# A change to a kernel

A Trainium2 kernel in raw Bass. Each change is traced through the code before it is run; then its result is given, and at the end why.

## The inputs

From the reference program:

~~~python
kernel_name = 'mk_dlrm_tower_d1_rec_r8_d7e81d'
~~~

The reference program's inputs, by name, type and shape:

~~~text
dense_ctx: float32 [512, 16]
ids: int32 [512, 32]
tbl_0: float32 [1000, 256]
tbl_1: float32 [1000, 256]
tbl_2: float32 [1250, 256]
tbl_3: float32 [12500, 256]
tbl_4: float32 [1000, 256]
tbl_5: float32 [1000, 256]
tbl_6: float32 [1000, 256]
tbl_7: float32 [1000, 256]
tbl_8: float32 [1250, 256]
tbl_9: float32 [1250, 256]
tbl_10: float32 [12500, 256]
tbl_11: float32 [1250, 256]
tbl_12: float32 [1000, 256]
tbl_13: float32 [1000, 256]
tbl_14: float32 [12500, 256]
tbl_15: float32 [12500, 256]
tbl_16: float32 [1000, 256]
tbl_17: float32 [12500, 256]
tbl_18: float32 [12500, 256]
tbl_19: float32 [1000, 256]
tbl_20: float32 [1250, 256]
tbl_21: float32 [12500, 256]
tbl_22: float32 [1250, 256]
tbl_23: float32 [12500, 256]
tbl_24: float32 [1250, 256]
tbl_25: float32 [1000, 256]
tbl_26: float32 [1000, 256]
tbl_27: float32 [1250, 256]
tbl_28: float32 [1250, 256]
tbl_29: float32 [1000, 256]
tbl_30: float32 [1250, 256]
tbl_31: float32 [1250, 256]
W_top1: float32 [512, 512]
b_top1: float32 [512]
W_top2: float32 [512, 256]
b_top2: float32 [256]
W_top3: float32 [256, 1]
~~~

## The kernel

This version passes the check below. Lines that stand in the diff are not repeated here, as marked.

~~~python
from contextlib import ExitStack
import concourse.bass as bass
from concourse import mybir
F32 = mybir.dt.float32
F32R = mybir.dt.float32r
I32 = mybir.dt.int32
ALU = mybir.AluOpType
ACT = mybir.ActivationFunctionType
P = 128
QUAD = 32
def table_bases(rows):
    bases, at = [], 0
    for r in rows:
        bases.append(at)
        at += r
    return bases
def dlrm_tower(nc, ids, row_base, tables, ids_small, small_tables, small_rows, spread, dense_t, identity,
               w1_pairs, w1_dense, b1, w2, b2, w3, out):
    FPG, SMALL = P // QUAD, ids_small.shape[0]
    GPF = ids.shape[2]
    F = FPG * GPF + SMALL
    D = tables.shape[1]
    BATCH = ids_small.shape[1]
    H1 = w1_pairs.shape[2]
    H2 = w2.shape[1]
    ND = dense_t.shape[0]
    SPT = P // F
    TPQ, TPG = 4, QUAD // SPT
    GPC, TPC = P // QUAD, P // SPT
    QPG, QPC = TPG // TPQ, TPC // TPQ
    STEPS = GPC * GPF
    PARTS = GPF + 1
    SMALL_AT = 3
    CHUNKS = BATCH // P
    GROUPS = CHUNKS * GPC
    KD = D // P
    JJ = F // FPG
    N1, N2 = H1 // P, H2 // P
# ... lines 39 to 45 stand in the diff
    L1_STEP, L2_STEP, L3_STEP = 8, 24, 27
    L1_PACE = 5
    L1_MATMULS = N1 * (JJ + 1)
    EARLY_STEP = GPF * (EARLY_QUADS // QPG + 1) + 1
# ... lines 50 to 58 stand in the diff
        def psum(name, shape):
            return ctx.enter_context(nc.psum_tensor(name, shape, F32))
        def sem(name):
            return ctx.enter_context(nc.semaphore(name))
        ids_sb = sb("ids_sb", [P, GROUPS, GPF], I32)
        base_sb = sb("base_sb", [P, GPF])
        idx = sb("idx", [P, (GROUPS + GPC) * GPF], I32)
        idx_now = sb("idx_now", [P, STEPS], I32)
        ids_small_sb = sb("ids_small_sb", [SMALL, BATCH], I32)
        ids_small_r = sb("ids_small_r", [SMALL, BATCH], F32R)
        spread_sb = sb("spread_sb", [SMALL, SMALL, VP])
        spread_r = sb("spread_r", [SMALL, SMALL, VP], F32R)
# ... lines 71 to 76 stand in the diff
        looked_up = sb("looked_up", [P, KD, SMALL, BATCH])
        ident = sb("ident", [P, P])
        rows = sb("rows", [P, STEPS, D])
        hi_lo = sb("hi_lo", [P, 2, KD, 2, QUAD * F], F32R)
        hi_hi = sb("hi_hi", [P, 2, TPQ, P])
        sums = sb("sums", [P, TPC, P])
        pairs = sb("pairs", [P, JJ, P])
        w1_sb = sb("w1_sb", [P, JJ, H1])
        w1d_sb = sb("w1d_sb", [ND, H1])
        dense_sb = sb("dense_sb", [ND, BATCH])
        b1_sb = sb("b1_sb", [P, N1])
        w2_sb = sb("w2_sb", [P, N1, H2])
        b2_sb = sb("b2_sb", [P, N2])
        w3_sb = sb("w3_sb", [P, N2])
# ... lines 91 to 102 stand in the diff
        weights_in = sem("weights_in")
        idx_made = sem("idx_made")
        idx_ready = sem("idx_ready")
        small_ids_ready = sem("small_ids_ready")
        ids_spread = sem("ids_spread")
        ids_all_ready = sem("ids_all_ready")
        small_rounded = sem("small_rounded")
        small_split = sem("small_split")
        small_used = sem("small_used")
        looked_act = sem("looked_act")
        looked_dve = sem("looked_dve")
        row_in = [sem(f"row_in{s}") for s in range(STEPS)]
        turned_ready = sem("turned_ready")
        parts_rounded = sem("parts_rounded")
        parts_split = sem("parts_split")
        quads_multiplied = sem("quads_multiplied")
        quads_copied = sem("quads_copied")
        quads_summed = sem("quads_summed")
        moved_act = sem("moved_act")
        moved_dve = sem("moved_dve")
        p1_done = sem("p1_done")
        h1_ready = sem("h1_ready")
        p2_done = sem("p2_done")
        h2_ready = sem("h2_ready")
        p3_done = sem("p3_done")
        y_ready = sem("y_ready")
        out_done = sem("out_done")
        SUM_START, MUL_START = 2, 2 * QPG
        WEIGHT_DMAS = 7
        block = ctx.enter_context(nc.Block())
        def move_pairs(copy, part, blocks):
            t0, t1 = ((0, EARLY_QUADS * TPQ), (EARLY_QUADS * TPQ, TPC))[part // 2]
            half = len(blocks) // 2
            blocks = (blocks[:half], blocks[half:], blocks)[part]
            for m in blocks:
                g, q = m // (P // QUAD), m % (P // QUAD)
                src = sums[QUAD * g:QUAD * (g + 1), t0:t1, QUAD * g + JJ * q:QUAD * g + JJ * (q + 1)]
                dst = pairs[QUAD * q:QUAD * (q + 1), :, SPT * t0 + g:SPT * t1:SPT].rearrange("p j t -> p t j")
                last = copy(dst, src)
            return last
        def gathered_part(g, j, which):
            part = hi_lo[:, g % 2, :, which, :].rearrange("p k (b f) -> p k b f", f=F)
            return part[:, :, :, j * FPG:(j + 1) * FPG]
# ... lines 146 to 169 stand in the diff
                        sp.wait_ge(small_in[n], 16 * k)
                    pieces = slice(n * (VC // LOADS), (n + 1) * (VC // LOADS))
# ... lines 172 to 177 stand in the diff
        @block.gpsimd
        def _(pool):
            with pool.Fori(0, CHUNKS) as c:
                for s in range(STEPS):
                    if s % GPF == 0:
                        pool.wait_ge(idx_ready, c * GPC + s // GPF + 1)
                        nc.gpsimd.nop(nofuse=True)
                    pool.indirect_dma_start(rows[:, s, :], None, tables,
                                            bass.IndirectOffsetOnAxis(idx_now[:, s:s + 1], 0)).then_inc(row_in[s], 16)
        @block.tensor
# ... lines 188 to 201 stand in the diff
                    pe.wait_ge(parts_split, (c * GPC + g + 1) * PARTS)
                if t % TPQ == 0:
                    pe.wait_ge(quads_summed, c * QPC + QPG * g + t // TPQ + 1)
                cols = slice(t * P, (t + 1) * P)
                for kd in range(KD):
                    last = nc.tensor.matmul(gram[:, t // TPQ, t % TPQ, :, :], hi_lo[:, g % 2, kd, 0, cols],
# ... lines 208 to 229 stand in the diff
                    cols = slice(n * P, (n + 1) * P)
                    if k == 0:
                        nc.tensor.matmul(p1[:, n, :], w1d_sb[:, cols], dense_sb[:, bass.ds(c * P, P)],
                                         start=True, stop=False)
                        continue
                    last = nc.tensor.matmul(p1[:, n, :], w1_sb[:, k - 1, cols], pairs[:, k - 1, :],
                                            start=False, stop=(k == JJ))
                    if m == L1_MATMULS - 1:
                        last.then_inc(p1_done, 1)
# ... lines 239 to 266 stand in the diff
                        second_layer(c - 1, s - L2_STEP)
                    if not first and s == L3_STEP:
# ... lines 269 to 285 stand in the diff
            with pe.Fori(1, CHUNKS) as c:
                chunk(c, False)
            c = CHUNKS - 1
            for t in range(TPG):
                multiply(c, GPC - 1, t)
            for _ in range(FILLERS):
                nc.tensor.matmul(turned[:, 0, 0:2, :].rearrange("p a b -> p (a b)"), hi_lo[:, 0, 0, 0, 0:P],
                                 hi_lo[:, 0, 0, 0, 0:2 * P], start=True, stop=True)
            pe.wait_ge(moved_act, c * MOVES + MOVES)
            pe.wait_ge(moved_dve, c * MOVES + MOVES)
            for n in range(N1):
                cols = slice(n * P, (n + 1) * P)
                nc.tensor.matmul(last_p1(n), w1d_sb[:, cols], dense_sb[:, c * P:(c + 1) * P], start=True, stop=False)
                for k in range(JJ):
                    last = nc.tensor.matmul(last_p1(n), w1_sb[:, k, cols], pairs[:, k, :],
                                            start=False, stop=(k == JJ - 1))
                last.then_inc(p1_done, 1)
            pe.wait_ge(y_ready, c + 1)
            for k in range(N1):
                pe.wait_ge(h1_ready, c + k + 1)
                for n in range(N2):
                    last = nc.tensor.matmul(last_p2(n), w2_sb[:, k, n * P:(n + 1) * P], h1[:, k, :],
                                            start=(k == 0), stop=(k == N1 - 1))
                    if k == N1 - 1:
                        last.then_inc(p2_done, 1)
            for k in range(N2):
                pe.wait_ge(h2_ready, c + k + 1)
                last = nc.tensor.matmul(last_p3, w3_sb[:, k:k + 1], h2[:, k, :], start=(k == 0), stop=(k == N2 - 1))
            last.then_inc(p3_done, 1)
        @block.scalar
        def _(act):
            def copy(dst, src):
                return nc.scalar.activation(dst, src, ACT.Copy)
            def round_gather(c, s):
                g, j = s // GPF, s % GPF
                if j == 0:
                    act.wait_ge(quads_multiplied, c * QPC + QPG * (g + 1))
                act.wait_ge(turned_ready, c * STEPS + s + 1)
                copy(gathered_part(g, j, 0), turned_rows(s)).then_inc(parts_rounded, 1)
            def round_small(c, g):
                copy(small_part(g, 0), looked_rows(c, g)).then_inc(parts_rounded, 1)
            def copy_quad(c, q):
                act.wait_ge(quads_summed, c * QPC + q + 1)
                act.wait_ge(quads_multiplied, c * QPC + (MUL_START + q + 1))
                copy(hi_hi[:, q % 2, :, :], gram[:, q % 2, :, 0, :]).then_inc(quads_copied, 1)
            def move(c, part):
                if part == 0:
                    act.wait_ge(p1_done, c + 1)
                act.wait_ge(quads_summed, c * QPC + (SUM_START + (EARLY_QUADS, QPC)[part // 2]))
                move_pairs(copy, part, range(0, ACT_BLOCKS)).then_inc(moved_act, 1)
            def finish_h1(c):
                act.wait_ge(weights_in, 16 * WEIGHT_DMAS)
                act.wait_ge(p1_done, c + 2)
                for n in range(N1):
                    last = nc.scalar.activation(h1[:, n, :], p1[:, n, :], ACT.Relu, bias=b1_sb[:, n:n + 1])
                last.then_inc(h1_ready, 1)
# ... lines 342 to 364 stand in the diff
                        if g:
# ... lines 366 to 372 stand in the diff
                    if s == H1_STEP and not first:
                        finish_h1(c - 1)
# ... lines 375 to 399 stand in the diff
            copy_quad(CHUNKS - 1, QPC - 2)
            copy_quad(CHUNKS - 1, QPC - 1)
# ... lines 402 to 415 stand in the diff
                nc.vector.tensor_copy(idx_now[:, g * GPF:(g + 1) * GPF],
                                      idx[:, bass.ds(c * STEPS + (STEPS + g * GPF), GPF)]).then_inc(idx_ready, 1)
            def sum_quad(c, q, first):
                if not first and q == 0:
                    dve.wait_ge(moved_act, c * MOVES - 1)
                if not first and q == EARLY_QUADS:
                    dve.wait_ge(moved_act, c * MOVES)
                dve.wait_ge(quads_copied, c * QPC + q + 1)
                nc.vector.scalar_tensor_tensor(out=sums[:, q * TPQ:(q + 1) * TPQ, :], in0=hi_hi[:, q % 2, :, :],
                                               scalar=0.5, in1=gram[:, q % 2, :, 1, :], op0=ALU.mult,
                                               op1=ALU.add).then_inc(quads_summed, 1)
            def move(c, part):
                if part == 0:
                    dve.wait_ge(p1_done, c + 1)
                dve.wait_ge(quads_summed, c * QPC + (SUM_START + (EARLY_QUADS, QPC)[part // 2]))
                move_pairs(nc.vector.tensor_copy, part, range(ACT_BLOCKS, BLOCKS)).then_inc(moved_dve, 1)
            def finish_h2(c):
# ... lines 433 to 462 stand in the diff
                        if g:
# ... lines 464 to 471 stand in the diff
                        move(c - 1, 2)
                    if s == H2_STEP and not first:
                        finish_h2(c - 1)
                    if EARLY_STEP <= s < EARLY_STEP + 2:
# ... lines 476 to 481 stand in the diff
            dve.wait_ge(ids_in, 16)
            dve.wait_ge(base_in, 16)
            nc.vector.tensor_tensor(idx_now[:, 0:GPF], ids_sb[:, 0, :], base_sb[:, :], ALU.add).then_inc(idx_ready, 1)
            nc.vector.tensor_tensor(idx[:, 0:GROUPS * GPF].rearrange("p (g j) -> p g j", j=GPF), ids_sb[:, :, :],
                                    base_sb[:, None, :].broadcast_to([P, GROUPS, GPF]), ALU.add).then_inc(idx_made, 1)
            dve.wait_ge(small_ids_in, 48)
            nc.vector.tensor_copy(ids_small_r[:, :], ids_small_sb[:, :]).then_inc(small_ids_ready, 1)
# ... lines 489 to 506 stand in the diff
            sum_quad(CHUNKS - 1, QPC - 2, False)
            sum_quad(CHUNKS - 1, QPC - 1, False)
            move(CHUNKS - 1, 2)
            c = CHUNKS - 1
            for n in range(N1):
                dve.wait_ge(p1_done, c + n + 2)
                nc.vector.tensor_scalar(h1[:, n, :], last_p1(n), b1_sb[:, n:n + 1], 0.0, ALU.add,
                                        ALU.max).then_inc(h1_ready, 1)
            for n in range(N2):
                dve.wait_ge(p2_done, c + n + 1)
                nc.vector.tensor_scalar(h2[:, n, :], last_p2(n), b2_sb[:, n:n + 1], 0.0, ALU.add,
                                        ALU.max).then_inc(h2_ready, 1)
            dve.wait_ge(p3_done, c + 1)
            nc.vector.tensor_copy(y[:, c * P:], last_p3).then_inc(y_ready, 1)
def kernel(**inputs):
    import numpy as np
    import concourse.bacc as bacc
    from concourse.bass_utils import run_bass_kernel_spmd
    n_small, pieces = 4, 8
    ids = np.asarray(inputs["ids"])
    batch, fields = ids.shape
    tables = [np.asarray(inputs[f"tbl_{f}"]) for f in range(fields)]
    w1, w2, w3 = (np.asarray(inputs[f"W_top{n}"]) for n in (1, 2, 3))
    n_pairs = fields * (fields - 1) // 2
    by_size = sorted(range(fields), key=lambda f: len(tables[f]))
    small = sorted(by_size[:n_small])
    gathered = [f for f in range(fields) if f not in small]
    at = np.array(gathered + small)
    v = len(tables[small[0]])
    assert all(len(tables[f]) == v for f in small) and v % pieces == 0 and v // pieces <= P
    per_gather = P // QUAD
    ids_gathered = ids[:, gathered].reshape(batch // QUAD, QUAD, -1, per_gather).transpose(3, 1, 0, 2)
    base = np.array(table_bases([len(tables[f]) for f in gathered]), np.float32)
    i, j = np.meshgrid(at, at, indexing="ij")
    a, b = np.minimum(i, j), np.maximum(i, j)
    row = np.where(i == j, n_pairs, a * fields - a * (a + 1) // 2 + b - a - 1)
    padded = np.concatenate([w1[:n_pairs], np.zeros((1, w1.shape[1]), w1.dtype)])
    order = row.reshape(fields, P // QUAD, -1).transpose(1, 0, 2).reshape(P, -1)
    arrays = {
        "ids": np.ascontiguousarray(ids_gathered.reshape(P, batch // QUAD, -1)),
        "row_base": np.repeat(base.reshape(-1, per_gather).T, QUAD, axis=0),
        "tables": np.concatenate([tables[f] for f in gathered]),
        "ids_small": np.ascontiguousarray(ids[:, small].T),
        "small_tables": np.stack([tables[f] for f in small]).reshape(n_small, v // pieces, pieces, -1),
        "small_rows": np.arange(v, dtype=np.float32).reshape(-1, pieces),
        "spread": np.repeat(np.eye(n_small, dtype=np.float32)[:, :, None], v // pieces, axis=2),
        "dense_t": np.ascontiguousarray(np.asarray(inputs["dense_ctx"]).T),
        "identity": np.eye(P, dtype=np.float32),
        "w1_pairs": padded[order],
        "w1_dense": w1[n_pairs:],
        "b1": np.ascontiguousarray(np.asarray(inputs["b_top1"]).reshape(-1, P).T),
        "w2": w2,
        "b2": np.ascontiguousarray(np.asarray(inputs["b_top2"]).reshape(-1, P).T),
        "w3": np.ascontiguousarray(w3[:, 0].reshape(-1, P).T),
    }
    nc = bacc.Bacc("TRN2", target_bir_lowering=False, num_devices=1)
    args = [nc.dram_tensor(name, a.shape, mybir.dt.from_np(a.dtype), kind="ExternalInput").ap()
            for name, a in arrays.items()]
    out = nc.dram_tensor("out", (1, batch), F32, kind="ExternalOutput").ap()
    dlrm_tower(nc, *args, out)
    result = run_bass_kernel_spmd(nc, [arrays], core_ids=[0]).results[0]["out"]
    return result.reshape(-1, 1)
~~~

## The check

Each version is built for the chip and then run in the instruction-level simulator with its race detector on. The run must end, and the outputs must be finite and agree with the reference within bounds. A version can fail by a data race, a semaphore race, a deadlock, NaN or inf, wrong values, a read of memory that it has not written, or a refusal by the build. The simulator fills memory that was never written with NaN and refuses most reads of bytes that still belong to an earlier tile. The race detector takes semaphore waits and drains, with what follows from them, as order. Queue order serves between TensorE's matmuls and transposes, except in the row-tile case below; on another engine it does not order a compute instruction's write after an earlier compute instruction's read, whatever the distance. It also counts as data races, when nothing orders them, two engines on one PSUM bank and 32-partition quadrant, reads included; two matmuls from different row tiles of one tiling mode into one bank and quadrant; and two Pool instructions in which different Q7 cores both read or both write the same 16 partitions, the cores being counted from each operand's start partition. A wait on an engine's compute instruction covers its earlier compute instructions. Most reads of SBUF or PSUM bytes last written under another tensor's name are refused, padding included.

## Change 1, to the kernel above

~~~diff
--- before.py
+++ after.py
@@ -39,7 +39,10 @@
     VP, VC = small_rows.shape
     LOADS = 4
     HOT_SLOTS = 4
-    LOOKUP_LAG = 2
+    EARLY_GROUPS = 2
+    GATHER_LAG = 2
+    BANKS = 3
+    BANK = [s % BANKS for s in range(STEPS - 1)] + [1]
     EARLY_QUADS = 4
     TILES_AT = ([], [0, 1], [2], [3], [4, 5], [6, 7], [])
     QUAD_AT = (4, 6)
@@ -50,9 +53,11 @@
     LATE_STEP = GPF - 1
     H1_STEP, H2_STEP, Y_STEP = L2_STEP - 1, L2_STEP + N2 - 1, L3_STEP
     FILLERS = 16
+    WARM_UP = 14
     BLOCKS, ACT_BLOCKS = 16, 6
     MOVES = 3
     assert D == 2 * P and F == QUAD and H1 == 4 * P and L1_STEP + 2 * L1_MATMULS // L1_PACE < L2_STEP
+    assert STEPS % BANKS == 1
     with ExitStack() as ctx:
         def sb(name, shape, dt=F32):
             return ctx.enter_context(nc.sbuf_tensor(name, shape, dt))
@@ -71,6 +76,8 @@
         small_rows_sb = sb("small_rows_sb", [VP, VC])
         ids_all = sb("ids_all", [VP, SMALL, BATCH])
         small_sb = sb("small_sb", [VP, SMALL, VC, D])
+        warm = sb("warm", [P, 2 * P], F32R)
+        warm_out = sb("warm_out", [P, 1])
         small_hi = sb("small_hi", [VP, HOT_SLOTS, D], F32R)
         small_lo = sb("small_lo", [VP, HOT_SLOTS, D], F32R)
         one_hot = sb("one_hot", [VP, HOT_SLOTS, BATCH], F32R)
@@ -91,12 +98,12 @@
         h1 = sb("h1", [P, N1, P])
         h2 = sb("h2", [P, N2, P])
         y = sb("y", [1, BATCH])
-        turned = psum("turned", [P, 2, 2 * KD, P])
+        turned = psum("turned", [P, BANKS, 2 * KD, P])
         gram = psum("gram", [P, 2, TPQ, 2, P])
         p1 = psum("p1", [P, N1, P])
-        p2 = psum("p2", [P, 4, P])
         ids_in = sem("ids_in")
         base_in = sem("base_in")
+        warm_ready = sem("warm_ready")
         small_ids_in = sem("small_ids_in")
         small_in = [sem(f"small_in{n}") for n in range(LOADS)]
         ident_in = sem("ident_in")
@@ -146,24 +153,25 @@
         def small_part(g, which):
             return hi_lo[:, g % 2, :, which, :].rearrange("p k (b f) -> p k b f", f=F)[:, :, :, F - SMALL:]
         def turned_rows(s):
-            return turned[:, s % 2, 0:KD, :].rearrange("p k (f b) -> p k b f", f=FPG)
+            return turned[:, BANK[s], 0:KD, :].rearrange("p k (f b) -> p k b f", f=FPG)
         def looked_rows(c, g):
             return looked_up[:, :, :, bass.ds(c * P + g * QUAD, QUAD)].rearrange("p k f b -> p k b f")
-        def part_at(j):
-            return j if j < SMALL_AT else j + 1
-        def lookup_bank(kd):
-            return gram[:, 0, kd * 2:kd * 2 + 2, :, :].rearrange("p t a b -> p (t a b)")
+        def parts_before(s):
+            return s // GPF * PARTS + s % GPF + (1 if s % GPF >= SMALL_AT else 0)
+        def lookup_bank(k, kd):
+            return gram[:, k % 2, kd * 2:kd * 2 + 2, :, :].rearrange("p t a b -> p (t a b)")
         def spread_bank(k):
-            bank = (turned[0:VP, 0, :, :], turned[0:VP, 1, :, :], p1[0:VP, :, :], p2[0:VP, :, :])[k]
+            bank = (p1[0:VP, :, :], *(turned[0:VP, n, :, :] for n in range(BANKS)))[k]
             return bank.rearrange("p a b -> p (a b)")
         def last_p1(n):
             return gram[:, n // 2, n % 2 * (TPQ // 2), 0, :]
         def last_p2(n):
-            return (p1, p2)[n][:, 0, :]
+            return (p1[:, 0, :], turned[:, 2, 0, :])[n]
         last_p3 = turned[0:1, 0, 0, :]
         @block.sync
         def _(sp):
             sp.dma_start(ids_sb[:, :, :], ids).then_inc(ids_in, 16)
+            sp.dma_start(ids_small_sb[:, :], ids_small).then_inc(small_ids_in, 16)
             for k in range(SMALL):
                 for n in range(LOADS):
                     if k:
@@ -172,6 +180,11 @@
                     sp.dma_start(small_sb[:, k, pieces, :], small_tables[k, :, pieces, :]).then_inc(small_in[n], 16)
             sp.dma_start(w1_sb[:, :, :], w1_pairs).then_inc(weights_in, 16)
             sp.dma_start(w2_sb[:, :, :], w2.rearrange("(k p) n -> p k n", p=P)).then_inc(weights_in, 16)
+            sp.dma_start(dense_sb[:, :], dense_t).then_inc(weights_in, 16)
+            sp.dma_start(w1d_sb[:, :], w1_dense).then_inc(weights_in, 16)
+            sp.dma_start(b1_sb[:, :], b1).then_inc(weights_in, 16)
+            sp.dma_start(b2_sb[:, :], b2).then_inc(weights_in, 16)
+            sp.dma_start(w3_sb[:, :], w3).then_inc(weights_in, 16)
             sp.wait_ge(y_ready, 1 + CHUNKS)
             sp.dma_start(out, y[:, :]).then_inc(out_done, 16)
             sp.wait_ge(out_done, 16)
@@ -188,14 +201,18 @@
         def _(pe):
             def turn(c, s, first):
                 g, j = s // GPF, s % GPF
-                if not (first and g == 0):
-                    before = PARTS * g + (part_at(j - 2) if j >= 2 else part_at(j - 2 + GPF) - PARTS)
-                    pe.wait_ge(parts_split, c * (PARTS * GPC) + before + 1)
-                elif j >= 2:
-                    pe.wait_ge(parts_split, j - 1)
+                if first and g < EARLY_GROUPS:
+                    if s >= BANKS:
+                        pe.wait_ge(parts_split, s - BANKS + 1)
+                elif s >= BANKS:
+                    last_user = max(n for n in range(s) if BANK[n] == BANK[s])
+                    pe.wait_ge(parts_split, c * (PARTS * GPC) + (parts_before(last_user) + 1))
+                else:
+                    last_user = max(n for n in range(STEPS) if BANK[n] == BANK[s])
+                    pe.wait_ge(parts_split, (c - 1) * (PARTS * GPC) + (parts_before(last_user) + 1))
                 pe.wait_ge(row_in[s], c * 16 + 16)
                 for kd in range(KD):
-                    last = nc.tensor.transpose(turned[:, s % 2, kd, :], rows[:, s, kd * P:(kd + 1) * P], ident[:, :])
+                    last = nc.tensor.transpose(turned[:, BANK[s], kd, :], rows[:, s, kd * P:(kd + 1) * P], ident[:, :])
                 last.then_inc(turned_ready, 1)
             def multiply(c, g, t):
                 if t == 0:
@@ -208,22 +225,29 @@
                                             hi_lo[:, g % 2, kd, :, cols], start=(kd == 0), stop=(kd == KD - 1))
                 if t % TPQ == TPQ - 1:
                     last.then_inc(quads_multiplied, 1)
-            def look_up(k, first):
+            def look_up(k):
+                if k == 1:
+                    pe.wait_ge(ident_in, 16)
+                    pe.wait_ge(ids_all_ready, SMALL)
                 for v in range(VC):
-                    slot = v % HOT_SLOTS
-                    pe.wait_ge(small_split, k * VC + v + 1)
+                    piece = k * VC + v
+                    pe.wait_ge(small_split, piece + 1)
                     for part, operand in enumerate((small_hi, small_lo)):
                         for kd in range(KD):
-                            if v == 0 and part == 0 and not first:
-                                pe.wait_ge((looked_act, looked_dve)[kd], k)
-                            last = nc.tensor.matmul(lookup_bank(kd), operand[:, slot, kd * P:(kd + 1) * P],
-                                                    one_hot[:, slot, :], start=(v == 0 and part == 0),
-                                                    stop=(v == VC - 1 and part == 1))
+                            if v == 0 and part == 0 and k >= 2:
+                                pe.wait_ge((looked_act, looked_dve)[kd], k - 1)
+                            last = nc.tensor.matmul(lookup_bank(k, kd),
+                                                    operand[:, piece % HOT_SLOTS, kd * P:(kd + 1) * P],
+                                                    one_hot[:, piece % HOT_SLOTS, :],
+                                                    start=(v == 0 and part == 0), stop=(v == VC - 1 and part == 1))
                     last.then_inc(small_used, 1)
+                    if 1 <= k <= EARLY_GROUPS and v < GPF:
+                        turn(0, (k - 1) * GPF + v, True)
             def first_layer(c, m0, m1):
                 for m in range(m0, min(m1, L1_MATMULS)):
                     if m == 0:
                         pe.wait_ge(weights_in, 16 * WEIGHT_DMAS)
+                        pe.wait_ge(y_ready, c + 1)
                         pe.wait_ge(moved_act, c * MOVES + MOVES)
                         pe.wait_ge(moved_dve, c * MOVES + MOVES)
                     n, k = m // (JJ + 1), m % (JJ + 1)
@@ -239,28 +263,27 @@
             def second_layer(c, n):
                 if n == 0:
                     pe.wait_ge(h1_ready, c + 1)
-                    pe.wait_ge(y_ready, c + 1)
                 for k in range(N1):
-                    last = nc.tensor.matmul(p2[:, n, :], w2_sb[:, k, n * P:(n + 1) * P], h1[:, k, :],
+                    last = nc.tensor.matmul(p1[:, n, :], w2_sb[:, k, n * P:(n + 1) * P], h1[:, k, :],
                                             start=(k == 0), stop=(k == N1 - 1))
                 if n == N2 - 1:
                     last.then_inc(p2_done, 1)
             def third_layer(c):
                 pe.wait_ge(h2_ready, c + 1)
                 for k in range(N2):
-                    last = nc.tensor.matmul(p2[0:1, 2, :], w3_sb[:, k:k + 1], h2[:, k, :],
+                    last = nc.tensor.matmul(p1[0:1, 2, :], w3_sb[:, k:k + 1], h2[:, k, :],
                                             start=(k == 0), stop=(k == N2 - 1))
                 last.then_inc(p3_done, 1)
             def chunk(c, first):
                 for s in range(STEPS):
                     g, j = s // GPF, s % GPF
-                    if not (first and g == 0):
+                    if not first or g >= EARLY_GROUPS:
                         turn(c, s, first)
-                        for t in TILES_AT[j]:
-                            if g:
-                                multiply(c, g - 1, t)
-                            else:
-                                multiply(c - 1, GPC - 1, t)
+                    for t in TILES_AT[j]:
+                        if g:
+                            multiply(c, g - 1, t)
+                        elif not first:
+                            multiply(c - 1, GPC - 1, t)
                     if not first and s >= L1_STEP:
                         first_layer(c - 1, (s - L1_STEP) * L1_PACE // 2, (s - L1_STEP + 1) * L1_PACE // 2)
                     if not first and L2_STEP <= s < L2_STEP + N2:
@@ -269,17 +292,15 @@
                         third_layer(c - 1)
             nc.tensor.sem_inc(quads_multiplied, MUL_START)
             nc.tensor.sem_inc(p1_done, 1)
+            pe.wait_ge(warm_ready, 1)
+            for _ in range(WARM_UP):
+                nc.tensor.matmul(turned[:, 0, 0:2, :], warm[:, 0:P], warm[:, :], start=True, stop=True)
             pe.wait_ge(small_ids_ready, 2)
             for k in range(SMALL):
                 nc.tensor.matmul(spread_bank(k), spread_r[:, k, :], ids_small_r[:, :],
                                  start=True, stop=True).then_inc(ids_spread, 1)
-            look_up(0, True)
-            pe.wait_ge(ident_in, 16)
-            pe.wait_ge(ids_all_ready, SMALL)
-            for j in range(GPF):
-                turn(0, j, True)
-            with pe.Fori(1, SMALL) as k:
-                look_up(k, False)
+            for k in range(SMALL):
+                look_up(k)
             pe.wait_ge(looked_act, SMALL)
             pe.wait_ge(looked_dve, SMALL)
             chunk(0, True)
@@ -342,23 +363,30 @@
             def copy_ids(k):
                 act.wait_ge(ids_spread, k + 1)
                 copy(ids_all[:, k, :], spread_bank(k)).then_inc(ids_all_ready, 1)
-            def round_small_table(k, first):
+            def round_small_table(k):
                 for v in range(VC):
+                    piece = k * VC + v
+                    if k == 0 and v % 2 == 0:
+                        copy_ids(v // 2)
                     if v % (VC // LOADS) == 0:
                         act.wait_ge(small_in[v * LOADS // VC], k * 16 + 16)
-                    if not (first and v < HOT_SLOTS):
-                        act.wait_ge(small_used, k * VC + (v - HOT_SLOTS + 1))
-                    copy(small_hi[:, v % HOT_SLOTS, :], small_sb[:, k, v, :]
-                         if first else small_sb[:, bass.ds(k, 1), v, :]).then_inc(small_rounded, 1)
-                    if v == LOOKUP_LAG and not first:
+                    if piece >= HOT_SLOTS:
+                        act.wait_ge(small_used, piece - HOT_SLOTS + 1)
+                    copy(small_hi[:, piece % HOT_SLOTS, :], small_sb[:, k, v, :]).then_inc(small_rounded, 1)
+                    if v == 0 and k:
                         copy_looked(k - 1)
+                    if 1 <= k <= EARLY_GROUPS and v >= GATHER_LAG:
+                        round_gather(0, (k - 1) * GPF + v - GATHER_LAG)
+                for j in range(VC - GATHER_LAG, GPF):
+                    if 1 <= k <= EARLY_GROUPS:
+                        round_gather(0, (k - 1) * GPF + j)
             def copy_looked(k):
                 act.wait_ge(small_used, k * VC + VC)
-                copy(looked_up[:, 0, bass.ds(k, 1), :], lookup_bank(0)).then_inc(looked_act, 1)
+                copy(looked_up[:, 0, k, :], lookup_bank(k, 0)).then_inc(looked_act, 1)
             def chunk(c, first):
                 for s in range(STEPS):
                     g, j = s // GPF, s % GPF
-                    if j == SMALL_AT:
+                    if j == SMALL_AT and (not first or g >= EARLY_GROUPS):
                         round_small(c, g)
                     if j in QUAD_AT and not (first and g == 0):
                         q = QUAD_AT.index(j)
@@ -366,7 +394,7 @@
                             copy_quad(c, QPG * (g - 1) + q)
                         else:
                             copy_quad(c - 1, QPG * (GPC - 1) + q)
-                    if not (first and g == 0):
+                    if not first or g >= EARLY_GROUPS:
                         round_gather(c, s)
                     if s == LATE_STEP and not first:
                         move(c - 1, 2)
@@ -375,25 +403,18 @@
                     if EARLY_STEP <= s < EARLY_STEP + 2:
                         move(c, s - EARLY_STEP)
             act.dma_start(base_sb[:, :], row_base).then_inc(base_in, 16)
-            act.dma_start(ids_small_sb[:, :], ids_small).then_inc(small_ids_in, 16)
             act.dma_start(spread_sb[:, :, :], spread).then_inc(small_ids_in, 16)
             act.dma_start(small_rows_sb[:, :], small_rows).then_inc(small_ids_in, 16)
             act.dma_start(ident[:, :], identity).then_inc(ident_in, 16)
-            act.dma_start(dense_sb[:, :], dense_t).then_inc(weights_in, 16)
-            act.dma_start(w1d_sb[:, :], w1_dense).then_inc(weights_in, 16)
-            act.dma_start(b1_sb[:, :], b1).then_inc(weights_in, 16)
-            act.dma_start(b2_sb[:, :], b2).then_inc(weights_in, 16)
-            act.dma_start(w3_sb[:, :], w3).then_inc(weights_in, 16)
+            act.wait_ge(warm_ready, 1)
+            copy(warm_out[:, :], warm[:, 0:1].bitcast(F32))
             for k in range(SMALL):
-                copy_ids(k)
-            round_small_table(0, True)
-            for j in range(GPF):
-                round_gather(0, j)
-            with act.Fori(1, SMALL) as k:
-                round_small_table(k, False)
+                round_small_table(k)
             copy_looked(SMALL - 1)
             act.wait_ge(looked_act, SMALL)
             act.wait_ge(looked_dve, SMALL)
+            for g in range(EARLY_GROUPS):
+                round_small(0, g)
             chunk(0, True)
             with act.Fori(1, CHUNKS) as c:
                 chunk(c, False)
@@ -402,14 +423,15 @@
             move(CHUNKS - 1, 2)
         @block.vector
         def _(dve):
-            def split_gather(c, s):
+            def split_gather(c, s, first):
                 g, j = s // GPF, s % GPF
-                dve.wait_ge(parts_rounded, c * (PARTS * GPC) + (PARTS * g + part_at(j) + 1))
+                before = s if first and g < EARLY_GROUPS else parts_before(s)
+                dve.wait_ge(parts_rounded, c * (PARTS * GPC) + (before + 1))
                 nc.vector.tensor_tensor(gathered_part(g, j, 1), turned_rows(s), gathered_part(g, j, 0).bitcast(F32),
                                         ALU.subtract).then_inc(parts_split, 1)
             def split_small(c, g, first):
-                at = GPF if first and g == 0 else SMALL_AT
-                dve.wait_ge(parts_rounded, c * (PARTS * GPC) + (PARTS * g + at + 1))
+                before = EARLY_GROUPS * GPF + g if first and g < EARLY_GROUPS else PARTS * g + SMALL_AT
+                dve.wait_ge(parts_rounded, c * (PARTS * GPC) + (before + 1))
                 nc.vector.tensor_tensor(small_part(g, 1), looked_rows(c, g), small_part(g, 0).bitcast(F32),
                                         ALU.subtract).then_inc(parts_split, 1)
             def renew_idx(c, g):
@@ -433,30 +455,38 @@
                 dve.wait_ge(weights_in, 16 * WEIGHT_DMAS)
                 dve.wait_ge(p2_done, c + 1)
                 for n in range(N2):
-                    last = nc.vector.tensor_scalar(h2[:, n, :], p2[:, n, :], b2_sb[:, n:n + 1], 0.0, ALU.add, ALU.max)
+                    last = nc.vector.tensor_scalar(h2[:, n, :], p1[:, n, :], b2_sb[:, n:n + 1], 0.0, ALU.add, ALU.max)
                 last.then_inc(h2_ready, 1)
             def finish_y(c):
                 dve.wait_ge(p3_done, c + 1)
-                nc.vector.tensor_copy(y[:, bass.ds(c * P, P)], p2[0:1, 2, :]).then_inc(y_ready, 1)
-            def split_small_table(k, first):
+                nc.vector.tensor_copy(y[:, bass.ds(c * P, P)], p1[0:1, 2, :]).then_inc(y_ready, 1)
+            def split_small_table(k):
+                dve.wait_ge(ids_all_ready, k + 1)
                 for v in range(VC):
-                    slot = v % HOT_SLOTS
-                    if not (first and v < HOT_SLOTS):
-                        dve.wait_ge(small_used, k * VC + (v - HOT_SLOTS + 1))
-                    nc.vector.tensor_scalar(one_hot[:, slot, :], ids_all[:, bass.ds(k, 1), :],
+                    piece = k * VC + v
+                    if piece >= HOT_SLOTS:
+                        dve.wait_ge(small_used, piece - HOT_SLOTS + 1)
+                    nc.vector.tensor_scalar(one_hot[:, piece % HOT_SLOTS, :], ids_all[:, k, :],
                                             small_rows_sb[:, v:v + 1], None, ALU.is_equal)
-                    dve.wait_ge(small_rounded, k * VC + v + 1)
-                    nc.vector.tensor_tensor(small_lo[:, slot, :], small_sb[:, bass.ds(k, 1), v, :],
-                                            small_hi[:, slot, :].bitcast(F32), ALU.subtract).then_inc(small_split, 1)
-                    if v == LOOKUP_LAG and not first:
+                    dve.wait_ge(small_rounded, piece + 1)
+                    nc.vector.tensor_tensor(small_lo[:, piece % HOT_SLOTS, :], small_sb[:, k, v, :],
+                                            small_hi[:, piece % HOT_SLOTS, :].bitcast(F32), ALU.subtract
+                                            ).then_inc(small_split, 1)
+                    if v == 0 and k:
                         copy_looked(k - 1)
+                    if 1 <= k <= EARLY_GROUPS and v >= GATHER_LAG:
+                        split_gather(0, (k - 1) * GPF + v - GATHER_LAG, True)
+                if 1 <= k <= EARLY_GROUPS:
+                    for j in range(VC - GATHER_LAG, GPF):
+                        split_gather(0, (k - 1) * GPF + j, True)
+                    renew_idx(0, k - 1)
             def copy_looked(k):
                 dve.wait_ge(small_used, k * VC + VC)
-                nc.vector.tensor_copy(looked_up[:, 1, bass.ds(k, 1), :], lookup_bank(1)).then_inc(looked_dve, 1)
+                nc.vector.tensor_copy(looked_up[:, 1, k, :], lookup_bank(k, 1)).then_inc(looked_dve, 1)
             def chunk(c, first):
                 for s in range(STEPS):
                     g, j = s // GPF, s % GPF
-                    if j == SMALL_AT:
+                    if j == SMALL_AT and (not first or g >= EARLY_GROUPS):
                         split_small(c, g, first)
                     if j in QUAD_AT and not (first and g == 0):
                         q = QUAD_AT.index(j)
@@ -464,8 +494,8 @@
                             sum_quad(c, QPG * (g - 1) + q, first)
                         else:
                             sum_quad(c - 1, QPG * (GPC - 1) + q, False)
-                    if not (first and g == 0):
-                        split_gather(c, s)
+                    if not first or g >= EARLY_GROUPS:
+                        split_gather(c, s, first)
                         if j == GPF - 1:
                             renew_idx(c, g)
                     if s == LATE_STEP and not first:
@@ -476,6 +506,7 @@
                         move(c, s - EARLY_STEP)
                     if s == Y_STEP and not first:
                         finish_y(c - 1)
+            nc.vector.memset(warm[:, :].bitcast(F32), 0.0).then_inc(warm_ready, 1)
             nc.vector.sem_inc(quads_summed, SUM_START)
             nc.vector.sem_inc(y_ready, 1)
             nc.vector.memset(idx[:, GROUPS * GPF:], 0)
@@ -489,18 +520,13 @@
             nc.vector.tensor_copy(spread_r[:, :, :], spread_sb[:, :, :]).then_inc(small_ids_ready, 1)
             dve.wait_ge(idx_made, 1)
             nc.vector.tensor_copy(idx_now[:, GPF:], idx[:, GPF:STEPS]).then_inc(idx_ready, GPC - 1)
-            dve.wait_ge(ids_all_ready, SMALL)
-            split_small_table(0, True)
-            for j in range(GPF):
-                dve.wait_ge(parts_rounded, j + 1)
-                nc.vector.tensor_tensor(gathered_part(0, j, 1), turned_rows(j), gathered_part(0, j, 0).bitcast(F32),
-                                        ALU.subtract).then_inc(parts_split, 1)
-            renew_idx(0, 0)
-            with dve.Fori(1, SMALL) as k:
-                split_small_table(k, False)
+            for k in range(SMALL):
+                split_small_table(k)
             copy_looked(SMALL - 1)
             dve.wait_ge(looked_act, SMALL)
             dve.wait_ge(looked_dve, SMALL)
+            for g in range(EARLY_GROUPS):
+                split_small(0, g, True)
             chunk(0, True)
             with dve.Fori(1, CHUNKS) as c:
                 chunk(c, False)
~~~

### Trace

1. The diff, hunk by hunk.
- Constants: `EARLY_GROUPS = 2`, `GATHER_LAG = 2`, `BANKS = 3`, a `BANK` list, `WARM_UP`, and an assert.
- SBUF: `warm` (F32R) and `warm_out`. PSUM: `turned` grows to three banks, `p2` goes. New semaphore `warm_ready`.
- Helpers: `turned_rows`, `parts_before`, `lookup_bank(k, kd)`, `spread_bank`, `last_p2`.
- Sync queue: takes `ids_small` and five weight loads from the Activation queue.
- TensorE: new waits in `turn`; `look_up` unrolled, with early turns; `second_layer` and `third_layer` write `p1`; warm-up matmuls; `chunk` skips turns of groups 0 and 1 when first.
- ScalarE: `round_small_table` unrolled, with early `round_gather`; `round_small` of groups 0 and 1 moved after the lookups.
- VectorE: the same for the splits, `split_small` and `renew_idx`; h2 and y are read from `p1`; memset of `warm`.

2. Shapes. D = 256, F = 32, FPG = 4, SMALL = 4, GPF = 7, PARTS = 8, GPC = 4, STEPS = 28, TPG = 8, QPG = 2, VC = 8, KD = 2. BATCH is 512 where `spread_bank(k)` (512 columns) receives `ids_small_r`, so CHUNKS = 4. The assert `STEPS % BANKS == 1` holds: 28 % 3 = 1.

3. PSUM space. `turned` is 3*4*128*4 = 6 KiB, `gram` 8 KiB, `p1` 2 KiB: 16 KiB, eight banks exactly. `lookup_bank(k, kd)` is 2*2*128 fp32, one bank, in half `k % 2` of `gram`. It fits.

4. Warm-up. `memset(warm...).then_inc(warm_ready, 1)` precedes both readers' `wait_ge(warm_ready, 1)`. The output `turned[:, 0, 0:2, :]` has 256 columns, as has `warm[:, :]`. The F32R bytes are written through a float32 bitcast; zero needs no rounding, and whether the builder wants an F32R producer the Trainium skill does not say. The later spread matmul into bank 0 follows on the same TensorE queue.

5. Moved DMAs. `small_ids_in` still totals 48 and `weights_in` still 7*16. Readers wait for the full totals. Closed.

6. Spread banks. `copy_ids` runs at v = 0, 2, 4, 6 of table 0, each after `ids_spread` k+1. Bank k is separate for each k, and TensorE first reuses a `turned` bank after `wait_ge(ids_all_ready, SMALL)` at k == 1. VectorE takes `ids_all_ready` k+1 before its one-hots. No conflict.

7. Can the unrolled lookup deadlock? At piece 8, ScalarE needs `small_used` 5, rounds it, then copies bank 0 after `small_used` 8; VectorE does likewise. TensorE piece 8 needs `small_split` 9, which comes before VectorE's `copy_looked(0)`. Piece 16 reuses half 0 after `looked_act` and `looked_dve` reach 1; piece 24 needs 2. Each copy that TensorE waits for there precedes the split that releases the table reusing its half. It moves.

8. Early turns. For k = 1 and v = 0, 1, 2, `turn(0, v, True)` waits for no split. At v = 3 it waits `parts_split` 1; VectorE split step 0 at its v = 2, before piece 11 that TensorE already consumed. At v = 6 it needs 4, reached at VectorE's v = 5. Step 6 is rounded in the tail loop `range(6, 7)`. For k = 2, step 7 needs 5, and seven exist by then. Step 13 needs 11. `round_gather` with j = 0 waits `quads_multiplied` 2 and 4, met by `MUL_START` = 4.

9. What order do the part counts now have? ScalarE and VectorE do gathers 0 to 13, then the small parts. So `parts_split` 1..14 are gathers; `split_small(0, 0, True)` makes 15 and `split_small(0, 1, True)` makes 16. The waits on the rounded count agree: `before = EARLY_GROUPS * GPF + g`, giving 15 and 16.

10. Who else reads this count? `multiply` keeps `pe.wait_ge(parts_split, (c * GPC + g + 1) * PARTS)`. For c = 0, g = 0 that is 8. In the old order, eight meant seven gathers plus the small part (`at = GPF if first and g == 0`). Now eight means gathers 0 to 7, and the small part of group 0 is number 15. The wait passes during k = 2.

11. Does another wait stand before the first `multiply(0, 0, 0)`? After the lookups TensorE has `wait_ge(looked_act, SMALL)` and `wait_ge(looked_dve, SMALL)`, then `chunk(0, True)`. Steps 0 to 6 skip turns and, being first, skip tiles. Step 7 has `TILES_AT[0] = []`. Step 8 has tiles 0 and 1 and no turn, as g = 1 < EARLY_GROUPS. The other wait in `multiply` is `quads_summed` 1, already met by `SUM_START` = 2. Nothing covers the small parts.

12. Are the bytes shared? Tile 0 reads `hi_lo[:, 0, kd, 0, 0:128]` and both halves of the same columns. Columns are (b f) with f of 32, so they hold f = 28..31 for four samples. `small_part(0, 0)` and `small_part(0, 1)` are exactly those fields, written by ScalarE in `round_small(0, 0)` and by VectorE in `split_small(0, 0, True)`. Both engines begin those after the same looked waits as TensorE. Reads and writes of these SBUF bytes on three engines are unordered, since the architecture page makes semaphores the only cross-engine order. Also, no earlier instruction wrote these fields, so an early matmul may pick up the NaN fill.

13. Group 1. `multiply(0, 1, 0)` waits for 16, covering both small splits. Later groups use the normal order: step 14 reuses bank 2 of step 11 and waits parts_before(11)+1 = 14; step 16 waits 16. Chunk 1 step 0 waits for step 24's split, step 1 for step 27's, step 2 for step 26's. Those hold.

14. `p1` reuse. `second_layer` writes after `h1_ready`, so ScalarE has read p1; `third_layer` follows `h2_ready`; the next `first_layer` waits `y_ready` c+1, after `finish_y`. The tail waits `y_ready` c+1 before `last_p2`. `turned[:, 2, 0, :]` is free once all splits are counted. Closed.

15. `renew_idx(0, 0)` follows the splits of steps 0 to 6, hence their transposes and gathers. This order already covers `idx_now` and `rows`.

16. Weighing. The one fault found is the stale threshold 8 in `multiply` for group 0 of chunk 0: its small columns are read by TensorE with nothing ordering the ScalarE and VectorE writes. This lack of order exists on every schedule, so the data race is ranked first. Reading unwritten bytes or NaN depends on timing and ranks behind. A builder objection to the F32R bitcast is only possible. The forecast is a data race on `hi_lo`.

Verdict before the run: it fails with a data race (chance of passing: 4 in 100).

### Result

The version read memory that it had not written, or went out of bounds.

~~~text
RuntimeError: Attempt to read data for sbuf tensor hi_lo (id: 25) accessed memory that's partially uninitialized
~~~

## Trying a fix

Steps 10 to 12 found this fault. The partially uninitialized bytes of `hi_lo` (id 25) are the small columns of chunk 0, group 0, which the stale threshold 8 lets `multiply` read. TensorE must see both early small splits, count 16, before `chunk(0, True)`; one wait there leaves later chunks alone.

~~~diff
--- before.py
+++ after.py
@@ -304,4 +304,5 @@
             pe.wait_ge(looked_act, SMALL)
             pe.wait_ge(looked_dve, SMALL)
+            pe.wait_ge(parts_split, EARLY_GROUPS * PARTS)
             chunk(0, True)
             with pe.Fori(1, CHUNKS) as c:
~~~

Count 16 is 14 gather splits plus two small splits, each after its ScalarE rounding, so every column of groups 0 and 1 is written and ordered before the first tile. ScalarE and VectorE reach these parts after the looked waits and, on VectorE, the `parts_rounded` waits, none of which needs TensorE work behind the new wait, so no cycle forms. The remaining risk is a second fault hidden behind the early stop, perhaps in the new bank order or in left-out lines; the printed counts for both appear consistent. Chance of passing: 90 in 100.

The patched version passed the check.

The run confirms that the unwritten read is gone and that no second fault shows in the check; the patched version was not run on a chip. The patch cures the fault with slightly more order than needed. "TensorE must see both early small splits, count 16" is false: group 0 needs 15, and `multiply` already waits for 16 for group 1. What it gives up is overlap between group 0's first tiles and `split_small(0, 1, True)`. The threshold in `multiply` is the other place to mend.

## Why change 1 failed

The rule is the code's own semaphore count: a threshold protects bytes only if their producer is among the increments counted or is ordered before one of them. Before the change the small part was the eighth split of group 0 (`at = GPF if first and g == 0`), so the same line covered it. On a chip, by the Trainium skill's architecture page, engines synchronise only through semaphores, so the matmul could take stale bytes.

The trace in hindsight. Steps 9 to 12 found the fault with correct numbers; step 16 misranked it. It said "Reading unwritten bytes or NaN depends on timing and ranks behind", without following what each engine does after the shared waits.

Step 11 already held the facts: in the first chunk TensorE skips turns and tiles until step 8 and issues `multiply(0, 0, 0)` with only satisfied waits. The low part needs `round_small(0, 0)`, which those same waits release, and then `split_small(0, 0, True)`, which also waits for that rounding's `parts_rounded` increment, and step 12 noted that nothing wrote these fields earlier. The matmul therefore stands ahead of a two-engine chain, and the first-write read is the expected event. The unordered pair is real as well, but the run reported the unwritten read.

Step 12 also spoke of picking up "the NaN fill"; the simulator refused the read instead. It called three engines unordered, although ScalarE's rounding and VectorE's split are ordered by `parts_rounded`. Group 1's threshold of 16 in step 13 was right.

To carry over. When a change reorders the producers counted by one semaphore, recount every remaining threshold on it. If the uncovered bytes are being written for the first time and the reader is likely to reach them ahead of their writers, forecast an unwritten read ahead of a race.
